# Ordering of the causal self-attention accumulation into the residual tile ahead of the second layernorm

A Trainium2 kernel in raw Bass, reviewed for correctness before it was run.

## The reference

~~~python
import numpy as np
import jax
import jax.numpy as jnp
def _softmax(x, axis=-1):
    return jax.nn.softmax(x, axis=axis)
def _gelu(x):
    return jax.nn.gelu(x, approximate=True)
def _silu(x):
    return jax.nn.silu(x)
def _sigmoid(x):
    return jax.nn.sigmoid(x)
def _layernorm(x, axis=-1, eps=1e-05):
    m = jnp.mean(x, axis=axis, keepdims=True)
    v = jnp.var(x, axis=axis, keepdims=True)
    return (x - m) / jnp.sqrt(v + eps)
def _scatter_add(tgt, idx, src, axis=0):
    return tgt.at[idx].add(src)
def _segment_sum(src, seg, n):
    return jax.ops.segment_sum(src, seg, n)
kernel_name = 'mk_decoder_preln_d1_seqx_r4_569246'
def setup_inputs(seed: int=0):
    np.random.seed(seed)
    _w = jnp.asarray
    def _rec_inputs():
        import jax
        import jax.numpy as jnp
        _rk = jax.random.key(seed)
        x = -0.0002928 + 1 * jax.random.normal(jax.random.fold_in(_rk, 1), (4, 1024, 256), jnp.float32)
        _lenS = 1024 - jax.random.randint(jax.random.fold_in(_rk, 7), (4,), 0, max(1, 1024 // 4) + 1, jnp.int32)
        _lenS2 = 154 - jax.random.randint(jax.random.fold_in(_rk, 8), (4,), 0, max(1, 154 // 4) + 1, jnp.int32)
        _ctx_1024P = jax.random.normal(jax.random.fold_in(_rk, 11), (4, 16, 256), jnp.float32)
        _ctx_1024c = jax.random.dirichlet(jax.random.fold_in(_rk, 511), 0.3 * jnp.ones((16,), jnp.float32), (4, 154))
        _ctx_1024t = jnp.einsum('bsk,bkd->bsd', _ctx_1024c, _ctx_1024P)
        _ctx_1024t = _ctx_1024t * jax.lax.rsqrt(jnp.mean(jnp.square(_ctx_1024t)) + 1e-12) * 0.953939
        ctx_1024 = -1.39393e-06 + 0.999914 * (_ctx_1024t + 0.3 * jax.random.normal(jax.random.fold_in(_rk, 611), (4, 154, 256), jnp.float32))
        return (x, ctx_1024)
    x, ctx_1024 = _rec_inputs()
    def _L0_attn_setup():
        import jax, jax.numpy as jnp
        import numpy as np
        B, T, H = (2, 512, 256)
        EXPAND, N = (2, 16)
        DIN = H * EXPAND
        EPS = 1e-06
        def rmsnorm(x, w):
            var = jnp.mean(x * x, axis=-1, keepdims=True)
            return x * jax.lax.rsqrt(var + EPS) * w
        def liquid_scan(x_in, a_mod, a_base, B_in, C_in):
            def step(h, inp):
                a_t, b_t, c_t, x_t = inp
                h = a_t[:, :, None] * a_base * h + b_t[:, None, :] * x_t[:, :, None]
                y_t = jnp.einsum('bdn,bn->bd', h, c_t)
                return (h, y_t)
            h0 = jnp.zeros((x_in.shape[0], DIN, N), x_in.dtype)
            xs = (jnp.swapaxes(a_mod, 0, 1), jnp.swapaxes(B_in, 0, 1), jnp.swapaxes(C_in, 0, 1), jnp.swapaxes(x_in, 0, 1))
            _, ys = jax.lax.scan(step, h0, xs)
            return jnp.swapaxes(ys, 0, 1)
        key = jax.random.key(seed)
        ks = jax.random.split(key, 9)
        s_h = 1.0 / np.sqrt(H)
        s_d = 1.0 / np.sqrt(DIN)
        return {'x': jax.random.normal(ks[0], (B, T, H), jnp.float32), 'norm_w': jnp.ones((H,), jnp.float32), 'in_proj_w': jax.random.normal(ks[1], (H, 2 * DIN), jnp.float32) * s_h, 'A_proj_w': jax.random.normal(ks[2], (DIN, DIN), jnp.float32) * s_d, 'A_proj_b': jax.random.normal(ks[3], (DIN,), jnp.float32) * 0.02, 'A_base': jnp.log(jnp.arange(1, N + 1, dtype=jnp.float32)), 'B_proj_w': jax.random.normal(ks[4], (DIN, N), jnp.float32) * s_d, 'C_proj_w': jax.random.normal(ks[5], (DIN, N), jnp.float32) * s_d, 'D': jnp.ones((DIN,), jnp.float32), 'out_proj_w': jax.random.normal(ks[6], (DIN, H), jnp.float32) * s_d}
    _L0_attn_all = _L0_attn_setup()
    _L0_attn_in = {k: v for k, v in _L0_attn_all.items() if k in ('norm_w', 'in_proj_w', 'A_proj_w', 'A_proj_b', 'A_base', 'B_proj_w', 'C_proj_w', 'D', 'out_proj_w')}
    del _L0_attn_all
    def _L0_xattn_setup():
        import jax, jax.numpy as jnp
        import numpy as np
        D_MODEL = 256
        NUM_HEADS = 16
        DEPTH = D_MODEL // NUM_HEADS
        def _split_heads(x):
            B, S, _ = x.shape
            return x.reshape(B, S, NUM_HEADS, DEPTH).transpose(0, 2, 1, 3)
        key = jax.random.key(seed)
        ks = jax.random.split(key, 8)
        B, S, D = (2, 512, D_MODEL)
        s = 1.0 / np.sqrt(D)
        return {'q': jax.random.normal(ks[0], (B, S, D), jnp.float32), 'k': jax.random.normal(ks[1], (B, S, D), jnp.float32), 'v': jax.random.normal(ks[2], (B, S, D), jnp.float32), 'Wq': jax.random.normal(ks[3], (D, D), jnp.float32) * s, 'bq': jnp.zeros((D,), jnp.float32), 'Wk': jax.random.normal(ks[4], (D, D), jnp.float32) * s, 'bk': jnp.zeros((D,), jnp.float32), 'Wv': jax.random.normal(ks[5], (D, D), jnp.float32) * s, 'bv': jnp.zeros((D,), jnp.float32), 'Wo': jax.random.normal(ks[6], (D, D), jnp.float32) * s, 'bo': jnp.zeros((D,), jnp.float32)}
    _L0_xattn_all = _L0_xattn_setup()
    _L0_xattn_in = {k: v for k, v in _L0_xattn_all.items() if k in ('Wq', 'bq', 'Wk', 'bk', 'Wv', 'bv', 'Wo', 'bo')}
    del _L0_xattn_all
    def _L0_ffn_setup():
        import jax, jax.numpy as jnp
        import numpy as np
        EPS = 1e-05
        N_HEADS = 16
        TOP_K = 2
        def _ln(x, g, b):
            m = x.mean(-1, keepdims=True)
            v = ((x - m) ** 2).mean(-1, keepdims=True)
            return (x - m) / jnp.sqrt(v + EPS) * g + b
        def _block_fwd(x, ln1_g, ln1_b, ln2_g, ln2_b, Wq, bq, Wk, bk, Wv, bv, Wo, bo, Wr, br, e_w1, e_b1, e_w2, e_b2):
            B, S, D = x.shape
            H = N_HEADS
            hd = D // H
            h = _ln(x, ln1_g, ln1_b)
            q = (h @ Wq + bq).reshape(B, S, H, hd).transpose(0, 2, 1, 3)
            k = (h @ Wk + bk).reshape(B, S, H, hd).transpose(0, 2, 1, 3)
            v = (h @ Wv + bv).reshape(B, S, H, hd).transpose(0, 2, 1, 3)
            scores = jnp.einsum('bhqd,bhkd->bhqk', q, k) / hd ** 0.5
            causal = jnp.tril(jnp.ones((S, S), dtype=bool))
            scores = jnp.where(causal, scores, -jnp.inf)
            attn = jax.nn.softmax(scores, axis=-1)
            o = jnp.einsum('bhqk,bhkd->bhqd', attn, v).transpose(0, 2, 1, 3).reshape(B, S, D)
            a = o @ Wo + bo + x
            h2 = _ln(a, ln2_g, ln2_b)
            logits = h2 @ Wr + br
            topv = jax.lax.top_k(logits, TOP_K)[0]
            kmask = logits >= topv[..., -1:]
            w = jax.nn.softmax(jnp.where(kmask, logits, -jnp.inf), axis=-1)
            mid = jax.nn.gelu(jnp.einsum('bsd,edf->bsef', h2, e_w1) + e_b1, approximate=False)
            eo = jnp.einsum('bsef,efd->bsed', mid, e_w2) + e_b2
            moe = jnp.einsum('bse,bsed->bsd', w, eo)
            return moe + a
        key = jax.random.key(seed)
        B, S, D, E = (1, 512, 256, 8)
        F = 4 * D
        ks = jax.random.split(key, 8)
        def n(k, shape):
            return jax.random.normal(k, shape, jnp.float32) * 0.02
        return dict(x=jax.random.normal(ks[0], (B, S, D), jnp.float32), ln1_g=jnp.ones((D,), jnp.float32), ln1_b=jnp.zeros((D,), jnp.float32), ln2_g=jnp.ones((D,), jnp.float32), ln2_b=jnp.zeros((D,), jnp.float32), Wq=n(ks[1], (D, D)), bq=jnp.zeros((D,), jnp.float32), Wk=n(ks[2], (D, D)), bk=jnp.zeros((D,), jnp.float32), Wv=n(ks[3], (D, D)), bv=jnp.zeros((D,), jnp.float32), Wo=n(ks[4], (D, D)), bo=jnp.zeros((D,), jnp.float32), Wr=n(ks[5], (D, E)), br=jnp.zeros((E,), jnp.float32), e_w1=n(ks[6], (E, D, F)), e_b1=jnp.zeros((E, F), jnp.float32), e_w2=n(ks[7], (E, F, D)), e_b2=jnp.zeros((E, D), jnp.float32))
    _L0_ffn_all = _L0_ffn_setup()
    _L0_ffn_in = {k: v for k, v in _L0_ffn_all.items() if k in ('ln1_g', 'ln1_b', 'ln2_g', 'ln2_b', 'Wq', 'bq', 'Wk', 'bk', 'Wv', 'bv', 'Wo', 'bo', 'Wr', 'br', 'e_w1', 'e_b1', 'e_w2', 'e_b2')}
    del _L0_ffn_all
    return {'x': x, 'ctx_1024': ctx_1024, 'L0_attn_norm_w': _L0_attn_in['norm_w'], 'L0_attn_in_proj_w': _L0_attn_in['in_proj_w'], 'L0_attn_A_proj_w': _L0_attn_in['A_proj_w'], 'L0_attn_A_proj_b': _L0_attn_in['A_proj_b'], 'L0_attn_A_base': _L0_attn_in['A_base'], 'L0_attn_B_proj_w': _L0_attn_in['B_proj_w'], 'L0_attn_C_proj_w': _L0_attn_in['C_proj_w'], 'L0_attn_D': _L0_attn_in['D'], 'L0_attn_out_proj_w': _L0_attn_in['out_proj_w'], 'L0_xattn_Wq': _L0_xattn_in['Wq'], 'L0_xattn_bq': _L0_xattn_in['bq'], 'L0_xattn_Wk': _L0_xattn_in['Wk'], 'L0_xattn_bk': _L0_xattn_in['bk'], 'L0_xattn_Wv': _L0_xattn_in['Wv'], 'L0_xattn_bv': _L0_xattn_in['bv'], 'L0_xattn_Wo': _L0_xattn_in['Wo'], 'L0_xattn_bo': _L0_xattn_in['bo'], 'L0_ffn_ln1_g': _L0_ffn_in['ln1_g'], 'L0_ffn_ln1_b': _L0_ffn_in['ln1_b'], 'L0_ffn_ln2_g': _L0_ffn_in['ln2_g'], 'L0_ffn_ln2_b': _L0_ffn_in['ln2_b'], 'L0_ffn_Wq': _L0_ffn_in['Wq'], 'L0_ffn_bq': _L0_ffn_in['bq'], 'L0_ffn_Wk': _L0_ffn_in['Wk'], 'L0_ffn_bk': _L0_ffn_in['bk'], 'L0_ffn_Wv': _L0_ffn_in['Wv'], 'L0_ffn_bv': _L0_ffn_in['bv'], 'L0_ffn_Wo': _L0_ffn_in['Wo'], 'L0_ffn_bo': _L0_ffn_in['bo'], 'L0_ffn_Wr': _L0_ffn_in['Wr'], 'L0_ffn_br': _L0_ffn_in['br'], 'L0_ffn_e_w1': _L0_ffn_in['e_w1'], 'L0_ffn_e_b1': _L0_ffn_in['e_b1'], 'L0_ffn_e_w2': _L0_ffn_in['e_w2'], 'L0_ffn_e_b2': _L0_ffn_in['e_b2']}
def reference(x, ctx_1024, L0_attn_norm_w, L0_attn_in_proj_w, L0_attn_A_proj_w, L0_attn_A_proj_b, L0_attn_A_base, L0_attn_B_proj_w, L0_attn_C_proj_w, L0_attn_D, L0_attn_out_proj_w, L0_xattn_Wq, L0_xattn_bq, L0_xattn_Wk, L0_xattn_bk, L0_xattn_Wv, L0_xattn_bv, L0_xattn_Wo, L0_xattn_bo, L0_ffn_ln1_g, L0_ffn_ln1_b, L0_ffn_ln2_g, L0_ffn_ln2_b, L0_ffn_Wq, L0_ffn_bq, L0_ffn_Wk, L0_ffn_bk, L0_ffn_Wv, L0_ffn_bv, L0_ffn_Wo, L0_ffn_bo, L0_ffn_Wr, L0_ffn_br, L0_ffn_e_w1, L0_ffn_e_b1, L0_ffn_e_w2, L0_ffn_e_b2):
    import jax
    import jax.numpy as jnp
    def _L0_attn_ref(x, norm_w, in_proj_w, A_proj_w, A_proj_b, A_base, B_proj_w, C_proj_w, D, out_proj_w):
        import jax, jax.numpy as jnp
        import numpy as np
        B, T, H = (2, 512, 256)
        EXPAND, N = (2, 16)
        DIN = H * EXPAND
        EPS = 1e-06
        def rmsnorm(x, w):
            var = jnp.mean(x * x, axis=-1, keepdims=True)
            return x * jax.lax.rsqrt(var + EPS) * w
        def liquid_scan(x_in, a_mod, a_base, B_in, C_in):
            def step(h, inp):
                a_t, b_t, c_t, x_t = inp
                h = a_t[:, :, None] * a_base * h + b_t[:, None, :] * x_t[:, :, None]
                y_t = jnp.einsum('bdn,bn->bd', h, c_t)
                return (h, y_t)
            h0 = jnp.zeros((x_in.shape[0], DIN, N), x_in.dtype)
            xs = (jnp.swapaxes(a_mod, 0, 1), jnp.swapaxes(B_in, 0, 1), jnp.swapaxes(C_in, 0, 1), jnp.swapaxes(x_in, 0, 1))
            _, ys = jax.lax.scan(step, h0, xs)
            return jnp.swapaxes(ys, 0, 1)
        residual = x
        xn = rmsnorm(x, norm_w)
        xz = xn @ in_proj_w
        x_in, z = jnp.split(xz, 2, axis=-1)
        x_in = jax.nn.silu(x_in)
        a_mod = jax.nn.sigmoid(x_in @ A_proj_w + A_proj_b)
        a_base = jax.nn.sigmoid(A_base)
        B_in = x_in @ B_proj_w
        C_in = x_in @ C_proj_w
        y = liquid_scan(x_in, a_mod, a_base, B_in, C_in)
        y = (y + D * x_in) * jax.nn.silu(z)
        return residual + y @ out_proj_w
    def _L0_xattn_ref(q, k, v, Wq, bq, Wk, bk, Wv, bv, Wo, bo):
        import jax, jax.numpy as jnp
        import numpy as np
        D_MODEL = 256
        NUM_HEADS = 16
        DEPTH = D_MODEL // NUM_HEADS
        def _split_heads(x):
            B, S, _ = x.shape
            return x.reshape(B, S, NUM_HEADS, DEPTH).transpose(0, 2, 1, 3)
        qh = _split_heads(q @ Wq + bq)
        kh = _split_heads(k @ Wk + bk)
        vh = _split_heads(v @ Wv + bv)
        scale = 1.0 / jnp.sqrt(jnp.float32(DEPTH))
        logits = jnp.einsum('bhqd,bhkd->bhqk', qh, kh) * scale
        weights = jax.nn.softmax(logits, axis=-1)
        attn = jnp.einsum('bhqk,bhkd->bhqd', weights, vh)
        B, H, S, d = attn.shape
        attn = attn.transpose(0, 2, 1, 3).reshape(B, S, H * d)
        return attn @ Wo + bo
    def _L0_ffn_ref(x, ln1_g, ln1_b, ln2_g, ln2_b, Wq, bq, Wk, bk, Wv, bv, Wo, bo, Wr, br, e_w1, e_b1, e_w2, e_b2):
        import jax, jax.numpy as jnp
        import numpy as np
        EPS = 1e-05
        N_HEADS = 16
        TOP_K = 2
        def _ln(x, g, b):
            m = x.mean(-1, keepdims=True)
            v = ((x - m) ** 2).mean(-1, keepdims=True)
            return (x - m) / jnp.sqrt(v + EPS) * g + b
        def _block_fwd(x, ln1_g, ln1_b, ln2_g, ln2_b, Wq, bq, Wk, bk, Wv, bv, Wo, bo, Wr, br, e_w1, e_b1, e_w2, e_b2):
            B, S, D = x.shape
            H = N_HEADS
            hd = D // H
            h = _ln(x, ln1_g, ln1_b)
            q = (h @ Wq + bq).reshape(B, S, H, hd).transpose(0, 2, 1, 3)
            k = (h @ Wk + bk).reshape(B, S, H, hd).transpose(0, 2, 1, 3)
            v = (h @ Wv + bv).reshape(B, S, H, hd).transpose(0, 2, 1, 3)
            scores = jnp.einsum('bhqd,bhkd->bhqk', q, k) / hd ** 0.5
            causal = jnp.tril(jnp.ones((S, S), dtype=bool))
            scores = jnp.where(causal, scores, -jnp.inf)
            attn = jax.nn.softmax(scores, axis=-1)
            o = jnp.einsum('bhqk,bhkd->bhqd', attn, v).transpose(0, 2, 1, 3).reshape(B, S, D)
            a = o @ Wo + bo + x
            h2 = _ln(a, ln2_g, ln2_b)
            logits = h2 @ Wr + br
            topv = jax.lax.top_k(logits, TOP_K)[0]
            kmask = logits >= topv[..., -1:]
            w = jax.nn.softmax(jnp.where(kmask, logits, -jnp.inf), axis=-1)
            mid = jax.nn.gelu(jnp.einsum('bsd,edf->bsef', h2, e_w1) + e_b1, approximate=False)
            eo = jnp.einsum('bsef,efd->bsed', mid, e_w2) + e_b2
            moe = jnp.einsum('bse,bsed->bsd', w, eo)
            return moe + a
        return _block_fwd(x, ln1_g, ln1_b, ln2_g, ln2_b, Wq, bq, Wk, bk, Wv, bv, Wo, bo, Wr, br, e_w1, e_b1, e_w2, e_b2)
    x = x + _L0_attn_ref(_layernorm(x, axis=-1), L0_attn_norm_w, L0_attn_in_proj_w, L0_attn_A_proj_w, L0_attn_A_proj_b, L0_attn_A_base, L0_attn_B_proj_w, L0_attn_C_proj_w, L0_attn_D, L0_attn_out_proj_w)
    x = x + _L0_xattn_ref(_layernorm(x, axis=-1), ctx_1024, ctx_1024, L0_xattn_Wq, L0_xattn_bq, L0_xattn_Wk, L0_xattn_bk, L0_xattn_Wv, L0_xattn_bv, L0_xattn_Wo, L0_xattn_bo)
    x = x + _L0_ffn_ref(_layernorm(x, axis=-1), L0_ffn_ln1_g, L0_ffn_ln1_b, L0_ffn_ln2_g, L0_ffn_ln2_b, L0_ffn_Wq, L0_ffn_bq, L0_ffn_Wk, L0_ffn_bk, L0_ffn_Wv, L0_ffn_bv, L0_ffn_Wo, L0_ffn_bo, L0_ffn_Wr, L0_ffn_br, L0_ffn_e_w1, L0_ffn_e_b1, L0_ffn_e_w2, L0_ffn_e_b2)
    return x
_drawn_inputs = setup_inputs
def setup_inputs(seed=0):
    import zlib
    import numpy as np
    out = dict(_drawn_inputs(seed))
    spreads = {'L0_attn_norm_w': (1.0, 0.2),
     'L0_attn_D': (1.0, 0.2),
     'L0_xattn_bq': (0.0, 0.716),
     'L0_xattn_bk': (0.0, 2.0),
     'L0_xattn_bv': (0.0, 0.1),
     'L0_xattn_bo': (0.0, 0.1),
     'L0_ffn_ln1_g': (1.0, 0.6),
     'L0_ffn_ln1_b': (0.0, 0.8),
     'L0_ffn_ln2_g': (1.0, 0.6),
     'L0_ffn_ln2_b': (0.0, 0.785),
     'L0_ffn_bq': (0.0, 0.8),
     'L0_ffn_bk': (0.0, 2.0),
     'L0_ffn_bv': (0.0, 0.784),
     'L0_ffn_bo': (0.0, 0.341),
     'L0_ffn_br': (0.0, 0.325),
     'L0_ffn_e_b1': (0.0, 0.8),
     'L0_ffn_e_b2': (0.0, 0.371)}
    factors = {'L0_attn_A_proj_b': 8.0,
     'L0_ffn_Wq': 8.0,
     'L0_ffn_Wk': 8.0,
     'L0_ffn_Wv': 5.716,
     'L0_ffn_Wo': 3.806}
    for name, (base, spread) in spreads.items():
        noise = np.random.default_rng([zlib.crc32(name.encode()), seed]).standard_normal(out[name].shape)
        drawn = base * np.exp(spread * noise) if base else spread * noise
        out[name] = jnp.asarray(drawn.astype(out[name].dtype))
    for name, factor in factors.items():
        out[name] = (out[name] * factor).astype(out[name].dtype)
    return out
~~~

## The kernel before

This version failed with a data race:

~~~text
RaceCondition: Single-core race (core 0)
READ(A) without proper synchronization with prior op WRITE(A) which is DVE instruction #1112, but this READ is only synchronized with DVE instructions through #1111.
Prior Instruction I-6471 : DVE TensorTensor wait:S[pe_done]>=459 out=[dt.float32@A_set+1024:[[2048, 128], [1, 1024]]] in=[dt.float32@A_set+1024:[[2048, 128], [1, 1024]], dt.float32@PS_set+1024:[[4096, 128], [1, 1024]]] op=AluOpType.add  update:S[dve_done]++1
Current Instruction I-6476 : DVE BNStats out=[dt.float32@st_set+24:[[48, 128], [1, 6]]] in=[dt.float32@A_set+1024:[[2048, 128], [1, 256]]]  update:S[dve_done]++1
~~~

Parts that the change does not touch are left out, as marked.

~~~python
from contextlib import ExitStack
import concourse.bass as bass
from concourse import mybir
F32 = mybir.dt.float32
F32R = mybir.dt.float32r
BF16 = mybir.dt.bfloat16
ALU = mybir.AluOpType
ACT = mybir.ActivationFunctionType
AX = mybir.AxisListType
P = 128
BANK = 512
MASKED = -1.0e30
STAGES = 4
class Stream:
    current = None
    def __init__(self):
        self.last = {}
    @staticmethod
    def note(mark):
        if Stream.current is not None:
            Stream.current.last[id(mark[0])] = mark
        return mark
def weave(*tracks):
# ... lines 24 to 26 left out
    while live:
        n = min(live, key=lambda k: at[k] / tracks[k][2])
        if tracks[n][0] is not None:
            Stream.current = tracks[n][0]
# ... lines 31 to 68 left out
def decoder_layer(nc, io, out, stages=4):
    x, ctxt = io["x"], io["ctx_1024"]
    B, T, D = x.shape
    S = ctxt.shape[1]
    DIN = io["L0_attn_A_proj_w"].shape[0]
    N = io["L0_attn_A_base"].shape[0]
    E, _, FF = io["L0_ffn_e_w1"].shape
    H = 16
    HD = D // H
    KD, KI, KF = D // P, DIN // P, FF // P
    TT = T // P
    NH2 = T // BANK
    SB = S // 2
    HG = 4
    G = H // HG
    SCALE = float(HD) ** -0.5
    CH = B * T // BANK
    scan_bc = nc.dram_tensor("scan_bc", (B, 2 * N, T), F32, kind="Internal").ap()
    x_store = nc.dram_tensor("x_store", (B, T, D), F32, kind="Internal").ap()
    stores = {name: [nc.dram_tensor(f"{name}_store{b}", (D // (HG * HD), 3, HD, HG, n), BF16, kind="Internal").ap()
                     for b in range(B)] for name, n in (("xq", T), ("xk", S), ("q", T), ("k", T))}
    h2_store = nc.dram_tensor("h2_store", (B, KD, P, T), F32, kind="Internal").ap()
    ctx = ExitStack()
    with ctx:
        def sem(name):
            return ctx.enter_context(nc.semaphore(name))
        def sb(name, shape, dt=F32, at=ctx):
            return at.enter_context(nc.sbuf_tensor(name, shape, dt))
# ... lines 97 to 107 left out
        PS = ctx.enter_context(nc.psum_tensor("PS", [P, 8, BANK], F32))
# ... lines 109 to 111 left out
        WT = sb("WT", [P, B, TT, E])
# ... lines 113 to 129 left out
        def settle(*more):
            for ln in (pe, act, dve, pool, sync):
                ln.wait(*Stream.current.last.values(), *more)
        def mean_var(stats, moments, src, *marks):
            dve.wait(*marks)
            for t in range(TT):
# ... lines 136 to 184 left out
        TQ = T // 4
        QTT = TQ // P
# ... lines 187 to 190 left out
        X = fb("X", [P, 2, TT, D])
# ... lines 192 to 205 left out
        def scan_block(b, w):
            xb = X[:, b % 2]
            settle()
            x_ready[b] = load(f"x{b % 2}", xb, x[b].rearrange("(t p) d -> p t d", p=P), x_slot_free[b % 2])
            m = mean_var(m_st, m_mv, lambda t: xb[:, t, :], x_ready[b])
            sc_m, r12 = norm_scales(m_sc, m_mv, 1e-5, 1e-6, m)
            yield 3
            for q in range(T // TQ):
# ... lines 214 to 237 left out
                for part, dst in ((0, xin), (1, z)):
                    i, free = pairs.take()
                    pe.wait(*free)
                    for c in range(KI):
                        m = project(pair(i)[:, c * TQ:(c + 1) * TQ],
                                    lambda k: w["in"][:, k, part * DIN + c * P:part * DIN + (c + 1) * P],
                                    lambda k, c0, c1: m_xT[:, k, c0:c1], KD, TQ)
                    m = pe.done(m)
                    act.wait(m)
# ... lines 247 to 254 left out
                pe.wait(*free)
                m = pe.done(project(pair(i)[0:2 * N, 0:TQ], lambda k: w["bc"][:, k, :],
                                    lambda k, c0, c1: xin[:, k, c0:c1], KI, TQ))
                act.wait(m)
                m = act.done(nc.scalar.copy(bcs[:], pair(i)[0:2 * N, 0:TQ]))
                pairs.free(i, m)
                cols = slice(q * TQ, (q + 1) * TQ)
                stored = load("bc_store", scan_bc[b, :, cols], bcs[:], m)
                yield 2
                i, free = pairs.take()
                pe.wait(*free)
                for c in range(KI):
                    m = project(pair(i)[:, c * TQ:(c + 1) * TQ], lambda k: w["A"][:, k, c * P:(c + 1) * P],
                                lambda k, c0, c1: xin[:, k, c0:c1], KI, TQ)
                m = pe.done(m)
                act.wait(m)
# ... lines 271 to 281 left out
                def inputs_of(n):
                    s, free = bc_ring.take()
                    spread = load(f"bc{s}", bc[:, s, :, :],
                                  scan_bc[b, n:n + N + 1:N, cols].partition_broadcast(P), stored, *free)
                    i, free = rd.take()
                    act.wait(*free)
# ... lines 288 to 341 left out
        STACK = (((0, 1, 2), 0), ((0, 1), 1), ((0,), 2))
        ROWS = 6 * HD
        QW = BANK
        QT = QW // P
        A = fb("A", [P, TT, D])
        xs, xT = fb("xs", [P, TT, D]), fb("xT", [P, KD, T])
        st, mv, sc = fb("st", [P, TT, 6]), fb("mv", [P, TT, 2]), fb("sc", [P, 4, TT])
        va = fb("va", [P, TT, H, HD + 1])
        parts, rest = fb("parts", [P, 2, 3, T], BF16), fb("rest", [P, T])
# ... lines 351 to 363 left out
        def split_projection(name, store, srcT, weight, bias, width, ready):
            pe.wait(ready)
            for c in range(KD):
                i, free = pairs.take()
                pe.wait(*free)
                m = pe.done(project(pair(i), lambda k: weight[:, k, c * P:(c + 1) * P],
                                    lambda k, c0, c1: srcT[:, k, c0:c1], KD, width))
                s, free = partr.take()
                act.wait(m, *free)
# ... lines 373 to 391 left out
                yield m
        def attention(q_store, k_store, kwidth, blocks, causal, stored, weight, bias_row, dst, dst_m):
            def stack(lane_name, to, source, *marks):
                row = 0
# ... lines 396 to 401 left out
            def fetch_keys(g):
                s, free = kslots.take()
                return s, stack(f"ks{s}", ks[:, s, :, 0:kwidth],
                                lambda term: k_store[g, term[1]:term[1] + 1].rearrange("r d j n -> r d (j n)")
                                .to_broadcast([len(term[0]), HD, HG * kwidth]), *stored, *free)
            def fetch_queries(g, q0):
                u, free = qslots.take()
                return u, stack(f"qs{u}", qs[:, u],
                                lambda term: q_store[g, 0:len(term[0]), :, :, q0:q0 + QW]
                                .rearrange("r d j n -> (r d) j n"), *stored, *free)
            def head(t, slot, j, rows):
                return t[0:rows, slot, j, :]
            def first_pass(g, q0, kslot, k_m, u, q_m, result):
# ... lines 415 to 417 left out
                for t in range(QT):
                    keys = q0 + (t + 1) * P if causal else kwidth
                    per = 4 if keys <= BANK // 2 else 2 if keys <= BANK else 1
                    for j0 in range(0, HG, per):
                        i, free = pairs.take()
                        pe.wait(*free)
                        for j in range(j0, j0 + per):
                            base = (0 if per == 1 else (j % 2) * BANK + (j - j0) // 2 * (BANK // 2))
                            for c0 in range(0, keys, BANK):
                                c1 = min(c0 + BANK, keys)
                                diag = causal and c1 == keys
                                m = nc.tensor.matmul(pair(i)[:, base + c0:base + c1],
                                                     head(qs, u, j, ROWS)[:, t * P:(t + 1) * P],
                                                     head(ks, kslot, j, ROWS)[:, c0:c1],
                                                     start=True, stop=not diag)
                                if diag:
                                    m = nc.tensor.matmul(pair(i)[:, base + keys - P:base + keys], ident_bf[:],
                                                         masks_bf[:, 0, :], start=False, stop=True)
                        m = pe.done(m)
                        dve.wait(m)
# ... lines 438 to 459 left out
                for j0 in range(0, HG, 2):
                    i, free = pairs.take()
                    pe.wait(m, *free)
                    for j in (j0, j0 + 1):
                        for t in range(QT):
                            c0 = (j - j0) * BANK + t * P
                            p_m = nc.tensor.matmul(pair(i)[ROWS:ROWS + 3, c0:c0 + P], neg[:, v, t, j, :],
                                                   ident_bf[:], start=True, stop=True)
                    p_m = pe.done(p_m)
                    act.wait(p_m)
# ... lines 470 to 475 left out
            def second_pass(g, q0, kslot, u, q_m, result):
                o, free = gath.take()
                gather = PS[:, 6 + o, :]
                pe.wait(ones_ready, q_m, *free)
                used = [n for n, (k0, _) in enumerate(blocks) if not causal or k0 < q0 + QW]
                def gather_values(n, a, ready_pt):
                    ksz = blocks[n][1]
                    pe.wait(*[m for _, m in ready_pt])
                    for j in range(HG):
# ... lines 485 to 492 left out
                for n in used:
                    k0, ksz = blocks[n]
                    a = max(k0 - q0, 0) if causal else 0
                    diag = causal and k0 >= q0
                    ready_pt = []
                    for j0 in range(0, HG, 2):
                        i, free = pairs.take()
                        pe.wait(*free)
                        for j in (j0, j0 + 1):
                            base = (j - j0) * BANK
                            m = nc.tensor.matmul(pair(i)[0:ksz, base + a:base + QW],
                                                 head(ks, kslot, j, ROWS + 2)[:, k0:k0 + ksz],
                                                 head(qs, u, j, ROWS + 2)[:, a:QW], start=True, stop=not diag)
                            if diag:
                                m = nc.tensor.matmul(pair(i)[0:ksz, base + a:base + a + P], ident_bf[:],
                                                     masks_bf[:, 1, :], start=False, stop=True)
                        m = pe.done(m)
                        k, free = ptr.take()
                        act.wait(m, *free)
                        m = act.done(nc.scalar.activation(
                            pt[0:ksz, k, :, a:QW],
                            pair(i).rearrange("p (j k) -> p j k", j=2)[0:ksz, :, a:QW], ACT.Exp, scale=SCALE))
                        pairs.free(i, m)
                        ready_pt.append((k, m))
                    if behind is not None:
                        gather_values(*behind)
                    behind = (n, a, ready_pt)
                    yield 4 * (QW - a) / 500
                m = gather_values(*behind)
                qslots.free(u, m)
                last = m
                v, free = rawr.take()
                act.wait(m, *free)
                r_m = act.done(nc.scalar.copy(raw[:, v, :], gather))
                gath.free(o, r_m)
                yield 1
                i, free = pairs.take()
                pe.wait(r_m, *free)
                for t in range(QT):
                    m = nc.tensor.matmul(pair(i)[:, t * HG:(t + 1) * HG], raw[:, v, t * P:(t + 1) * P],
                                         sel_sum[:], start=True, stop=True)
                m = pe.done(m)
                dve.wait(m)
                m = dve.done(nc.vector.reciprocal(rq[:].rearrange("p t j -> p (t j)"),
                                                  pair(i)[:, 0:QT * HG]))
                dve.wait(m)
                w_m = dve.done(nc.vector.tensor_copy(
                    rqw[:].rearrange("p t j r -> p (t j) r"),
                    rq[:].rearrange("p t j -> p (t j)").unsqueeze(2).to_broadcast([P, QT * HG, 32])))
                pairs.free(i, w_m)
                yield 1
                i, free = pairs.take()
                pe.wait(w_m, *free)
                for t in range(QT):
                    m = nc.tensor.matmul(pair(i)[:, t * P:(t + 1) * P],
                                         rqw[:, t, :, :].rearrange("p j r -> p (j r)"), ident[:],
                                         start=True, stop=True)
                m = pe.done(m)
                e, free = oTr.take()
                dve.wait(m, *free)
                m = dve.done(nc.vector.tensor_tensor(oT[:, e, :], raw[:, v, :], pair(i)[:, 0:QW], ALU.mult))
                pairs.free(i, m)
                rawr.free(v, m)
                yield 1
                i, free = pairs.take()
                pe.wait(m, *free)
                for t in range(QT):
                    p_o = pair(i)[:, t * D:(t + 1) * D]
                    m = nc.tensor.matmul(p_o, oT[:, e, t * P:(t + 1) * P], weight[:, g, :],
                                         start=True, stop=g > 0)
                    if g == 0:
                        m = nc.tensor.matmul(p_o, ones_row[:], bias_row, start=False, stop=True)
                m = pe.done(m)
                oTr.free(e, m)
                part = flat(dst[:, q0 // P:q0 // P + QT, :])
                dve.wait(m, dst_m[q0 // QW])
                dst_m[q0 // QW] = m = dve.done(nc.vector.tensor_tensor(part, part, pair(i), ALU.add))
                pairs.free(i, m)
                result.append(last)
                yield 1
            units = [(g, q0) for g in range(G) for q0 in range(0, T, QW)]
            fetched, keys_of, got = {}, {}, {}
            def fetch(n):
                if n < len(units):
                    g, q0 = units[n]
                    if q0 == 0:
                        keys_of[g] = fetch_keys(g)
                    fetched[n] = fetch_queries(g, q0)
            def start(n, result):
                g, q0 = units[n]
                return first_pass(g, q0, *keys_of[g], *fetched.pop(n), result)
            fetch(0)
            fetch(1)
            got = []
            yield from start(0, got)
            for n in range(len(units)):
                g, q0 = units[n]
                fetch(n + 2)
                nxt, done = [], []
                second = second_pass(g, q0, keys_of[g][0], *got[0], done)
                tracks = [(None, second, 1.0)]
                if n + 1 < len(units):
                    tracks.append((None, start(n + 1, nxt), 1.0))
                yield from weave(*tracks)
                if q0 == T - QW:
                    kslots.free(keys_of[g][0], done[0])
                got = nxt
        def values(srcT, weight, bias_row, blocks, ready):
            pe.wait(ready)
            for n, (k0, ksz) in enumerate(blocks):
                i, free = pairs.take()
                pe.wait(*free)
                for k in range(KD):
                    nc.tensor.matmul(pair(i)[0:ksz, 0:D], srcT[:, k, k0:k0 + ksz], weight[:, k, :],
                                     start=(k == 0), stop=False)
                m = pe.done(nc.tensor.matmul(pair(i)[0:ksz, 0:D], ones_row[:, 0:ksz], bias_row,
                                             start=False, stop=True))
                act.wait(m, va_ready)
                m = act.done(nc.scalar.copy(
                    va[0:ksz, n, :, 0:HD], pair(i)[0:ksz, 0:D].rearrange("p (h d) -> p h d", d=HD)))
                pairs.free(i, m)
                pe.wait(m) if n == len(blocks) - 1 else None
                yield 1
        cx = flat(raw[:])[0:SB, 0:2 * D].rearrange("p (n d) -> p n d", n=2)
        cT = flat(A[:])[:, 0:KD * S].rearrange("p (k s) -> p k s", k=KD)
        def cross_block(b):
            xb = X[:, b % 2]
            settle()
            w, w_m = load_weights(cross_table, w_room[:])
            ctx_in = load("ctx", cx, ctxt[b].rearrange("(n p) d -> p n d", p=SB))
            m = mean_var(st, mv, lambda t: xb[:, t, :], x_ready[b])
            m, r1 = norm_scales(sc, mv, 1e-5, None, m)
            yield 3
            dve.wait(m)
            for t in range(TT):
                m = normed(xs[:, t, :], xb[:, t, :], mv, t, r1)
            x_m = transpose_tokens(xT, xs, None, None, m)
            yield 4
            i, free = pairs.take()
            pe.wait(ctx_in, *free)
            for k in range(KD):
                for n in range(2):
                    m = nc.tensor.transpose(pair(i)[:, k * BANK + n * SB:k * BANK + (n + 1) * SB],
                                            cx[:, n, k * P:(k + 1) * P], ident[0:SB, 0:SB])
            m = pe.done(m)
            act.wait(m)
            c_m = act.done(nc.scalar.copy(cT, pair(i).rearrange("p (k s) -> p k s", k=2)[:, :, 0:S]))
            pairs.free(i, c_m)
            blocks = [(0, SB), (SB, SB)]
            for ln in (pe, act, dve):
                ln.wait(w_m)
            stored = []
            for m in split_projection("xk", stores["xk"][b], cT, w["xWk"], w["xbk"], S, c_m):
                stored.append(m)
                yield 1
            for m in split_projection("xq", stores["xq"][b], xT, w["xWq"], w["xbq"], T, x_m):
                stored.append(m)
                yield 3
            yield from values(cT, w["xWv"], w["xbv"], blocks, c_m)
            yield from attention(stores["xq"][b], stores["xk"][b], S, blocks, False, stored, w["xWo"], w["xbo"], xb, [x_ready[b], x_ready[b]])
        lg, top, ex, keep = (fb(n, [P, TT, e]) for n, e in (("lg", E), ("top", 8), ("ex", E), ("keep", E)))
        sm = fb("sm", [P, 2, TT])
        def self_block(b):
            xb = X[:, b % 2]
            settle()
            w, w_m = load_weights(self_table, w_room[:])
            m = mean_var(st, mv, lambda t: xb[:, t, :])
            m, r12 = norm_scales(sc, mv, 1e-5, 1e-5, m)
            yield 3
            dve.wait(m)
            for t in range(TT):
                normed(A[:, t, :], xb[:, t, :], mv, t, sc[:, 0, :])
                m = normed(xs[:, t, :], xb[:, t, :], mv, t, r12)
            for ln in (pe, act, dve):
                ln.wait(w_m)
            x_m = transpose_tokens(xT, xs, w["g1"], w["b1"], m)
            yield 5
            stored = []
            for m in split_projection("k", stores["k"][b], xT, w["Wk"], w["bk"], T, x_m):
                stored.append(m)
                yield 3
            for m in split_projection("q", stores["q"][b], xT, w["Wq"], w["bq"], T, x_m):
                stored.append(m)
                yield 3
            blocks = [(n * P, P) for n in range(TT)]
            yield from values(xT, w["Wv"], w["bv"], blocks, x_m)
            yield from attention(stores["q"][b], stores["k"][b], T, blocks, True, stored, w["Wo"], w["bo"], A, [None, None])
            m = mean_var(st, mv, lambda t: A[:, t, :])
            m, r = norm_scales(sc, mv, 1e-5, None, m)
            yield 3
            dve.wait(m)
            for t in range(TT):
                m = normed(xs[:, t, :], A[:, t, :], mv, t, r)
            base_m = dve.done(nc.vector.tensor_tensor(flat(xb), flat(xb), flat(A[:]), ALU.add))
            h_m = transpose_tokens(xT, xs, w["g2"], w["b2"], m)
            for k in range(KD):
                h2_stored[b] = load("h2_store", h2_store[b, k], xT[:, k, :], h_m)
            yield 5
            i, free = pairs.take()
            pe.wait(h_m, *free)
            for t in range(TT):
                o = pair(i)[:, t * E:(t + 1) * E]
                for k in range(KD):
                    nc.tensor.matmul(o, xT[:, k, t * P:(t + 1) * P], w["Wr"][:, k, :],
                                     start=(k == 0), stop=False)
                m = nc.tensor.matmul(o, ones_row[:], w["br"], start=False, stop=True)
            m = pe.done(m)
            dve.wait(m)
            m = dve.done(nc.vector.tensor_copy(flat(lg[:]), pair(i)[:, 0:TT * E]))
            pairs.free(i, m)
            dve.wait(m)
            for t in range(TT):
                m = dve.done(nc.vector.max(top[:, t, :], lg[:, t, :]))
            dve.wait(m)
            dve.done(nc.vector.tensor_tensor(keep[:], lg[:], top[:, :, 1:2].to_broadcast([P, TT, E]),
                                             ALU.is_ge))
            m = dve.done(nc.vector.tensor_tensor(lg[:], lg[:], top[:, :, 0:1].to_broadcast([P, TT, E]),
                                                 ALU.subtract))
            act.wait(m)
            m = act.done(nc.scalar.activation(ex[:], lg[:], ACT.Exp))
            dve.wait(m)
            m = dve.done(nc.vector.tensor_tensor(ex[:], ex[:], keep[:], ALU.mult))
            dve.wait(m)
            m = dve.done(nc.vector.tensor_reduce(sm[:, 0, :], ex[:], AX.X, ALU.add))
            dve.wait(m)
            m = dve.done(nc.vector.reciprocal(sm[:, 1, :], sm[:, 0, :]))
            dve.wait(m)
            m = dve.done(nc.vector.tensor_tensor(
                WT[:, b], ex[:], sm[:, 1, :].unsqueeze(2).to_broadcast([P, TT, E]), ALU.mult))
            yield 4
            i, free = pairs.take()
            pe.wait(m, *free)
            for t in range(TT):
                m = nc.tensor.transpose(pair(i)[0:E, t * P:(t + 1) * P], WT[:, b, t, :], ident[:])
            m = pe.done(m)
            wT = flat(xs[0:E, 0:T // D, :])
            dve.wait(m)
            m = dve.done(nc.vector.tensor_copy(wT, pair(i)[0:E]))
            pairs.free(i, m)
            pe.wait(m)
            for t0 in range(0, TT, 4):
                i, free = pairs.take()
                pe.wait(*free)
                for t in range(t0, t0 + 4):
                    m = nc.tensor.matmul(pair(i)[:, (t - t0) * D:(t - t0 + 1) * D],
                                         wT[:, t * P:(t + 1) * P], w["eb2"], start=True, stop=True)
                m = pe.done(m)
                dve.wait(m, base_m)
                dst4 = flat(xb[:, t0:t0 + 4, :])
                m = dve.done(nc.vector.tensor_tensor(dst4, dst4, pair(i), ALU.add))
                pairs.free(i, m)
            x_stored[b] = x_slot_free[b % 2] = load(
                "x_store", x_store[b].rearrange("(t p) d -> p t d", p=P), xb, m)
            yield 3
        def mixture(at):
            h2 = sb("h2", [P, KD, 2, B * T], F32R, at=at)
            w1 = sb("w1", [P, 2, KD, 2, FF], F32R, at=at)
            w2 = sb("w2", [P, 2, KF, 2, D], F32R, at=at)
            raw = sb("raw_e", [P, 2, BANK], at=at)
            eb1 = sb("eb1", [P, E, KF], at=at)
            mid = sb("mid", [P, KF, 2, BANK], F32R, at=at)
            gl = sb("gl", [P, 3, BANK], at=at)
            X = sb("X_all", [P, B, TT, D], at=at)
            x_ready = [load(f"x_back{b}", X[:, b], x_store[b].rearrange("(t p) d -> p t d", p=P), x_stored[b])
                       for b in range(B)]
            raws, gls, hbanks, obanks = Ring(2), Ring(3), Ring(4), Ring(2)
            act.wait(load("eb1", eb1[:], io["cols_L0_ffn_e_b1"]))
            def split(engine, ns, dst_hi, dst_lo, src, *marks):
                engine.wait(*marks)
                m = engine.done(ns.tensor_copy(dst_hi, src))
                engine.wait(m)
                return engine.done(ns.tensor_tensor(dst_lo, src, dst_hi.bitcast(F32), ALU.subtract))
            w_free = {("w1", 0): None, ("w1", 1): None, ("w2", 0): None, ("w2", 1): None}
            def expert_weights(e):
                marks = []
                W1, W2 = (io[n][e].rearrange("(k p) n -> p k n", p=P) for n in ("L0_ffn_e_w1", "L0_ffn_e_w2"))
                c1 = [(slice(k, k + 1), slice(n, n + BANK)) for k in range(KD) for n in range(0, FF, BANK)]
                c2 = [(slice(k, k + BANK // D), slice(0, D)) for k in range(0, KF, BANK // D)]
                for name, dst, src, pieces in (("w1", w1, W1, c1), ("w2", w2, W2, c2)):
                    for ks_, ns_ in pieces:
                        r, free = raws.take()
                        flat = raw[:, r, :].rearrange("p (k n) -> p k n", k=ks_.stop - ks_.start)
                        m = load(f"raw{r}", flat, src[:, ks_, ns_], *free)
                        m = split(pool, nc.gpsimd, dst[:, e % 2, ks_, 0, ns_], dst[:, e % 2, ks_, 1, ns_],
                                  flat, m, w_free[name, e % 2])
                        raws.free(r, m)
                    marks.append(m)
                return marks
            w_ready = [expert_weights(0)]
            h2_ready = []
            for b in range(B):
                for t0 in range(0, T, BANK):
                    for k in range(KD):
                        r, free = raws.take()
                        m = load(f"raw{r}", raw[:, r, :], h2_store[b, k, :, t0:t0 + BANK], h2_stored[b], *free)
                        o = slice(b * T + t0, b * T + t0 + BANK)
                        m = split(dve, nc.vector, h2[:, k, 0, o], h2[:, k, 1, o], raw[:, r, :], m)
                        raws.free(r, m)
                    h2_ready.append(m)
            mid_free = [None] * KF
            PARTS = ((0, 0), (0, 1), (1, 0))
            def up(e, c, f):
                i, free = hbanks.take()
                pe.wait(w_ready[e][0], h2_ready[c], *free)
                for k in range(KD):
                    for a, bb in PARTS:
                        m = nc.tensor.matmul(PS[:, i, :], w1[:, e % 2, k, a, f * P:(f + 1) * P],
                                             h2[:, k, bb, c * BANK:(c + 1) * BANK],
                                             start=(k == 0 and (a, bb) == (0, 0)),
                                             stop=(k == KD - 1 and (a, bb) == PARTS[-1]))
                h_m = pe.done(m)
                g, free = gls.take()
                act.wait(h_m, *free)
                m = act.done(nc.scalar.activation(gl[:, g, :], PS[:, i, :], ACT.Gelu, bias=eb1[:, e, f:f + 1]))
                hbanks.free(i, m)
                return h_m, g, m
            def down(e, c, f, o, mid_m):
                pe.wait(mid_m, w_ready[e][1])
                for t in range(BANK // P):
                    acc = PS[:, 4 + 2 * o + t // 2, (t % 2) * D:(t % 2 + 1) * D]
                    for a, bb in PARTS:
                        first = f == 0 and t % 2 == 0 and (a, bb) == (0, 0)
                        m = nc.tensor.matmul(acc, mid[:, f, a, t * P:(t + 1) * P], w2[:, e % 2, f, bb, :],
                                             start=first, stop=(f == KF - 1 and (a, bb) == PARTS[-1]),
                                             skip_group_check=True)
                return pe.done(m)
            chunks = [(e, c) for e in range(E) for c in range(CH)]
            mid_m, o_slot = {}, {}
            for n in range(len(chunks) + 1):
                for f in range(KF):
                    if n < len(chunks):
                        e, c = chunks[n]
                        h_m, g, g_m = up(e, c, f)
                    if n > 0:
                        pe_, pc = chunks[n - 1]
                        if f == 0:
                            o_slot[n - 1], free = obanks.take()
                            pe.wait(*free)
                        d_m = mid_free[f] = down(pe_, pc, f, o_slot[n - 1], mid_m[f])
                    if n < len(chunks):
                        mid_m[f] = split(dve, nc.vector, mid[:, f, 0, :], mid[:, f, 1, :], gl[:, g, :],
                                         g_m, mid_free[f])
                        gls.free(g, mid_m[f])
                if n < len(chunks) and c == CH - 1:
                    w_free["w1", e % 2] = h_m
                if n > 0:
                    e, c = chunks[n - 1]
                    b = c * BANK // T
                    dve.wait(d_m, x_ready[b])
                    for t in range(BANK // P):
                        tile = (c * BANK % T) // P + t
                        m = dve.done(nc.vector.scalar_tensor_tensor(
                            X[:, b, tile, :], PS[:, 4 + 2 * o_slot[n - 1] + t // 2, (t % 2) * D:(t % 2 + 1) * D],
                            WT[:, b, tile, e:e + 1], X[:, b, tile, :], ALU.mult, ALU.add))
                    obanks.free(o_slot[n - 1], m)
                    x_ready[b] = m
                    if e == E - 1 and (c + 1) * BANK % T == 0:
                        out_m = load("out", out[b].rearrange("(t p) d -> p t d", p=P), X[:, b], m)
                    if c == CH - 1:
                        w_free["w2", e % 2] = d_m
                if n < len(chunks) and chunks[n][1] == 1 and chunks[n][0] + 1 < E:
                    w_ready.append(expert_weights(chunks[n][0] + 1))
            sync.wait(out_m)
        def load_weights(table, room=None, *marks):
            w, at = {}, 0
            for name, (shape, parts, zero) in table.items():
                if room is None:
                    t = fb(f"w_{name}", shape)[:]
                else:
                    size = 1
                    for n in shape[1:]:
                        size *= n
                    t = room[0:shape[0], at:at + size]
# ... lines 866 to 884 left out
        def rows(name, k):
            src = io[name]
            return ([P, k, src.shape[1]], lambda t: [(t, src.rearrange("(k p) n -> p k n", p=P))], False)
        def column(name, k):
            return ([P, k], lambda t: [(t, io["cols_" + name])], False)
        def row(name):
            return ([1, io[name].shape[0]], lambda t: [(t, io[name].unsqueeze(0))], False)
        def head_rows(name):
            src = io[name]
            return ([P, G, D], lambda t: [(t[32 * j:32 * j + HD, :, :],
                                           src.rearrange("(g j d) n -> j d g n", j=HG, d=HD)[j])
                                          for j in range(HG)], True)
        h2_stored, x_stored = [None] * B, [None] * B
        mamba_table = {
            "norm": column("L0_attn_norm_w", KD), "in": rows("L0_attn_in_proj_w", KD),
            "bc": ([P, KI, 2 * N], lambda t: [
                (t[:, :, 0:N], io["L0_attn_B_proj_w"].rearrange("(k p) n -> p k n", p=P)),
                (t[:, :, N:2 * N], io["L0_attn_C_proj_w"].rearrange("(k p) n -> p k n", p=P))], False),
            "A": rows("L0_attn_A_proj_w", KI), "Ab_half": column("L0_attn_A_proj_b", KI),
            "Dw": column("L0_attn_D", KI), "out": rows("L0_attn_out_proj_w", KI),
            "abase_half": ([P, N], lambda t: [(t, io["L0_attn_A_base"].partition_broadcast(P))], False),
        }
        cross_table = {
# ... lines 908 to 912 left out
        self_table = {
# ... lines 914 to 917 left out
            "Wv": rows("L0_ffn_Wv", KD), "bv": row("L0_ffn_bv"),
            "Wo": head_rows("L0_ffn_Wo"), "bo": row("L0_ffn_bo"),
            "Wr": rows("L0_ffn_Wr", KD), "br": row("L0_ffn_br"),
            "eb2": ([E, D], lambda t: [(t, io["L0_ffn_e_b2"])], False),
        }
        w_scan, w_m = load_weights(mamba_table)
# ... lines 924 to 933 left out
        def attention_blocks(b):
            if stages >= 2:
                yield from cross_block(b)
            if stages >= 3:
                yield from self_block(b)
            else:
                x_stored[b] = x_slot_free[b % 2] = load(
                    "x_store", x_store[b].rearrange("(t p) d -> p t d", p=P), X[:, b % 2], *attns.last.values(), x_ready[b])
        SCAN_LENGTH, ATTN_LENGTH = 400.0, 700.0
# ... lines 943 to 961 left out
_COLUMNS = ["L0_attn_norm_w", "L0_attn_A_proj_b", "L0_attn_D", "L0_xattn_bq", "L0_xattn_bk",
            "L0_ffn_ln1_g", "L0_ffn_ln1_b", "L0_ffn_ln2_g", "L0_ffn_ln2_b", "L0_ffn_bq", "L0_ffn_bk"]
_OUT_SHAPE = (4, 1024, 256)
def kernel(**inputs):
    import numpy as np
    import concourse.bacc as bacc
    from concourse.bass_utils import run_bass_kernel_spmd as run
    nc = bacc.Bacc("TRN2", target_bir_lowering=False, num_devices=1)
    r = np.arange(128)
# ... lines 971 to 981 left out
    for name, value in {**inputs, **columns, **consts}.items():
        a = np.ascontiguousarray(value)
        arrays["in_" + name] = a
        io[name] = nc.dram_tensor("in_" + name, a.shape, mybir.dt.from_np(a.dtype), kind="ExternalInput").ap()
    out = nc.dram_tensor("out_x", _OUT_SHAPE, F32, kind="ExternalOutput").ap()
# ... lines 987 to 990 left out
~~~

## The change

Self-attention accumulates its output projection into `A`, one 512-token half at a time over four head groups, and the layernorm statistics for the MoE branch are then taken from `A`. The change names the list in which `attention` records the latest VectorE mark for each half. It hands those marks to `mean_var`, so that the statistics start only after both halves have their last addition. The cross-attention call and all arithmetic stay as they were.

~~~diff
--- before.py
+++ after.py
@@ -675,10 +675,11 @@
                 stored.append(m)
                 yield 3
             blocks = [(n * P, P) for n in range(TT)]
             yield from values(xT, w["Wv"], w["bv"], blocks, x_m)
-            yield from attention(stores["q"][b], stores["k"][b], T, blocks, True, stored, w["Wo"], w["bo"], A, [None, None])
-            m = mean_var(st, mv, lambda t: A[:, t, :])
+            a_ready = [None, None]
+            yield from attention(stores["q"][b], stores["k"][b], T, blocks, True, stored, w["Wo"], w["bo"], A, a_ready)
+            m = mean_var(st, mv, lambda t: A[:, t, :], *a_ready)
             m, r = norm_scales(sc, mv, 1e-5, None, m)
             yield 3
             dve.wait(m)
             for t in range(TT):
~~~

## The check

The check is the build for the chip, then a run in the instruction-level simulator with its race detector on. The run must end, and the outputs must be finite and agree with the reference within bounds. The ways it can end:

A. it passes
B. a data race: two accesses to the same memory (SBUF, PSUM or DRAM) that nothing orders, a PSUM bank conflict among them
C. a semaphore race: a wait that different increments can meet, or an increment or clear that is not ordered with a wait and can change what the wait sees
D. deadlock or hang: instructions wait on each other for ever, whether the build finds the cycle, the simulator stops, or the run times out
E. NaN or inf turns up in an output or on the way
F. wrong values: finite, but they differ from the reference by more than the check allows
G. a read of memory that was never written or still holds another tile's data, or an access out of bounds
H. the build refuses the kernel: no space, an operand or instruction that the hardware rules do not allow, or a check of the builder such as low-precision accumulation
I. the chip stops the program with an error

## The review, before the run

**The reported race.** The failing read is BNStats at `A_set+1024`, which is token tile 4, the first tile of the second half. The unordered write is the addition over elements 1024..2047, the unit `(g=3, q0=512)`. Instructions I-6472 to I-6475 fit the four BNStats of the first half, which were already ordered. Only one mark was missing. The Trainium skill's "VectorE: DVE Perf Modes" says program order on VectorE does not make a same-engine read-after-write safe, so a semaphore wait is the right remedy.

**Does the list hold the right marks?**
- `second_pass` runs `dst_m[q0 // QW] = m = dve.done(...)`. T=1024 and QW=512 give indices 0 and 1, which fits `[None, None]`.
- The list is mutated in place, and `*a_ready` is expanded only after `yield from attention(...)` is exhausted.
- Units run g=0..3 with q0=0, 512. Each `weave` holds one `second_pass` plus the next `first_pass`, so two additions to one half never overlap. After unit 8 the list holds the marks of (3,0) and (3,512).
- The initial `None` entries still reach `dve.wait(m, dst_m[...])`, as they did before. That path ran through all eight units.
- `mean_var` begins with `dve.wait(*marks)`. Both marks come from DVE instructions already issued, so the self-wait cannot deadlock.

**Later readers of `A`.** `normed(xs..., A...)` and `base_m` follow on DVE after that wait. Cross-attention of the next block writes `cT` over `A` from ScalarE, but `settle()` first makes every lane wait on the stream's last marks, DVE included.

**Code after the old stopping point, not reached by the failing run:**
- `xs` is rewritten by DVE. Its earlier PE transposes precede PE marks that DVE has since waited on.
- `xT` is rewritten for h2. Earlier projection and `values` matmuls precede the PE transposes whose mark gates the copy. The two `h2_store` DMAs share one lane, so the last mark should count both, and the next block's `settle()` covers them.
- `xb`: the eb2 additions wait on `base_m`. The store waits on the last DVE mark, which also covers the first half. `x_slot_free` gates the reload of the slot.
- Router: `keep` reads `lg`, then the next DVE op rewrites `lg` with no wait. This is write-after-read on one engine, not the reported read-after-write, and no wait orders the two. `keep` is read only after ACT's mark, which follows a later DVE mark.
- `wT` is 8 × 1024 over four `xs` tiles, and the additions cover 4·256 = 1024 columns. Shapes agree.

**Cross-attention.** It passes a fresh list of two `x_ready[b]` marks and drops the updated ones. The next reader of `xb` is `self_block`, whose `settle()` waits on the last DVE mark. That path already ran in the simulator.

**Mixture.**
- `hbanks` uses PSUM banks 0–3 and `obanks` uses 4–7.
- In `down`, only the even tile of each bank starts. Under the written-bits rule in "PSUM — Partial Sum Buffer", the odd tile's first matmul finds clear bits and overwrites.
- `mid_free`, `gls` and the `w_free` slots for (e+1)%2 are set before expert e+1 is loaded at chunk 1.
- SBUF is about 202 KiB plus constants. The change alters no allocation, and the earlier version built.

**Numerics.** The change adds only waits. `base_m` adds x to a, and a already contains the layernormed residual, which matches `x + moe + a`. Top-2 routing is sensitive to small errors, but logits are formed with fp32 weights and attention uses split bf16 terms.

**Least trust.** The tail of `self_block` from `norm_scales` through the `x_store` write deserves the least, together with the hand-over into `mixture`. The failing run had not reached them, and the body of `transpose_tokens` and the hand-over code are left out. Apart from the two `lg` accesses in the router, no unordered pair turned up in the visible lines.

Chances: A 0.74, B 0.11, C 0.01, D 0.02, E 0.01, F 0.08, G 0.01, H 0.01, I 0.01.

Forecast: A

## The result

The version passed the check.

## Why

**The reported pair.** `A` has 8 × 256 = 2048 elements per partition. The write at `A_set+1024`, 1024 long, is therefore the second 512-token half. The read of 256 elements at the same offset is token tile 4, and its output `st_set+24` agrees, since 4 · 6 = 24. Both accesses are on VectorE. The Trainium skill's "VectorE: DVE Perf Modes" states that program order on that engine does not protect a read after a write, so a semaphore wait was needed.

**Why only the second half was open.** In the last unit, `oT` is written by VectorE, PE waits for that mark in `pe.wait(m, *free)`, and VectorE waits for PE before its addition. The `dve_done` count is cumulative, so this chain already covered the write of `oT` and every VectorE instruction before it, the first half's last addition among them. It could not cover the addition itself. The tool text agrees: the write is #1112 and the read is ordered only through #1111.

**What closes it.** `dst_m[q0 // QW] = m = dve.done(...)` fills the caller's list in place, at indices 0 and 1. `*a_ready` is expanded after `yield from attention(...)` has ended, so it holds the two final marks. `mean_var` then calls `dve.wait(*marks)` ahead of its loop. Both awaited instructions come earlier in the same queue, so the wait can be met.

**Slips that would have kept the race (not run).** Expanding the list before `attention` would pass two `None` values, which the wait evidently accepts, because the first additions also start from `None`. Passing only `a_ready[0]` would leave tile 4 open. Copying the list inside `attention` would leave the caller's entries at `None`.

**The cross-attention call.** It still passes an anonymous list and loses the marks. Its next reader of `xb`, the first `mean_var` of `self_block`, also has no marks, but `settle()` precedes it and waits on `Stream.current.last`. The earlier run got past this place and raced only at the later `mean_var`, which has no `settle()` between the additions and itself.

**Code the failing run had not reached.**
- `xb`: `dve.wait(m, base_m)` orders the expert-bias additions behind the sum with `A`, and the store waits for the last addition. Without `base_m`, that pair would rest on the other waits that come in between.
- `down`: four accumulators share two banks per slot and stay open over all `f`. `first = f == 0 and t % 2 == 0 and (a, bb) == (0, 0)` clears each bank once. By the skill's "PSUM — Partial Sum Buffer", a start on the odd tile as well would clear the even tile's bits, and its `f == 1` matmul would overwrite the partial sum without an error.
- `mid`: `down` for chunk n−1 is issued before `split` rewrites `mid[:, f]` for chunk n, and `split` waits on `mid_free[f]`. Swapping the two would replace the activations before use.
- Weights: the marks for the slot of expert e+1 are set by the end of chunk (e, 0), and the reload is issued at the end of chunk (e, 1).

**Not settled.** The pass covers these places as a whole. It does not isolate which wait each one needs, and it does not show how close the values came to the bounds. Helper bodies that are left out, such as `load` and `transpose_tokens`, are supported only by the pass.

## On a chip

The skill page "ScalarE: Activation LUTs" reports `exp` measured off by up to 165 ULP on inputs in [1, 2), and `Exp` feeds the attention and router weights here. Whether top-2 choices near a tie would come out the same on a chip rests on nothing shown.

## The review in hindsight

The forecast of A was right. The deciding step was to follow the list object: "The list is mutated in place, and `*a_ready` is expanded only after `yield from attention(...)` is exhausted." Together with the index check (0 and 1 for T=1024 and QW=512), this showed that the wait receives the second half's final mark.

The second useful step was to go on past the old stopping point, through the router, the `xb` additions and `mixture`, because a race report says nothing about code after it.

One argument was thinner than it could be. That "only one mark was missing" was supported by instruction numbers that fit four BNStats of the first half. The code gives a firmer reason: the final addition's wait on PE, which itself waited on the preceding VectorE multiply, covers that multiply and every VectorE instruction before it, the first half's last addition among them.

## What to carry to other kernels

When a race is fixed by passing completion marks out of a generator or helper through a list, check that the caller holds the same list object and reads it only after the helper has finished, since an early read can yield empty or stale marks and wait for too little. A VectorE instruction that reads what an earlier VectorE instruction wrote needs a semaphore wait that covers that write, or an explicit drain between them, even when the two stand next to each other in the code. A race report covers only what had run when the check stopped, so trace the remaining code before trusting the fix.
